# A change to a kernel

A Trainium2 kernel in raw Bass. Each change is traced through the code before it is run; then its result is given, and at the end why.

## The kernel

This version passes the check below. Parts that the changes do not touch are left out, as marked.

~~~python
from contextlib import ExitStack
import concourse.bass as bass
from concourse import mybir
F32 = mybir.dt.float32
F32R = mybir.dt.float32r
F16 = mybir.dt.float16
I32 = mybir.dt.int32
U32 = mybir.dt.uint32
ALU = mybir.AluOpType
ACT = mybir.ActivationFunctionType
AX = mybir.AxisListType
P = 128
EPS = 1e-5
def shapes_of(x, ssm_kernel, gate_w, w_gate):
    s = {}
    s["B"], s["CH"], s["L"] = x.shape
    s["H"] = ssm_kernel.shape[0]
    s["HD"] = s["CH"] // s["H"]
    s["E"], _, s["F"] = w_gate.shape
    s["LB"] = s["L"] // P
    s["HALVES"] = s["CH"] // P
    s["HEADS_PER_TILE"] = P // s["HD"]
    s["TOKENS"] = s["B"] * s["CH"]
    s["TILES"] = s["TOKENS"] // P
    return s
def identities(nc, s, ctx):
    ident = ctx.enter_context(nc.sbuf_tensor("ident", [P, P], F32))
    ident16 = ctx.enter_context(nc.sbuf_tensor("ident16", [P, P], F16))
    zeroed = ctx.enter_context(nc.semaphore("ident_zeroed"))
    drawn = ctx.enter_context(nc.semaphore("ident_drawn"))
    with nc.Block() as block:
        @block.gpsimd
        def _(pool):
            pool.memset(ident[:, :], 0.0).then_inc(zeroed, 1)
            pool.wait_ge(zeroed, 1)
            pool.affine_select(out=ident[:, :], in_=ident[:, :], compare_op=ALU.not_equal, fill=1.0,
                               base=0, pattern=[[-1, P]], channel_multiplier=1).then_inc(drawn, 1)
        @block.vector
        def _(dve):
            dve.wait_ge(drawn, 1)
            dve.tensor_copy(ident16[:, :], ident[:, :]).then_inc(zeroed, 1)
    s["passed"] = ctx.enter_context(nc.semaphore("waits_passed"))
    return ident, ident16
def pass_waits(eng, s):
    eng.sem_inc(s["passed"], 1)
def run_skewed(eng, tiles, stages, unroll=2, side=None, peeled=0):
    deepest = max(lag for lag, _ in stages)
    first = max(peeled, -(-deepest // unroll))
    for step in range(first * unroll):
        if side:
            side(step // unroll, step % unroll)
        for lag, stage in stages:
            if step >= lag:
                stage((step - lag) // unroll, (step - lag) % unroll)
    if first < tiles // unroll:
        with eng.Fori(first, tiles // unroll) as turn:
            for k in range(unroll):
                if side:
                    side(turn, k)
                for lag, stage in stages:
                    stage(turn + (k - lag) // unroll, (k - lag) % unroll)
    for step in range(tiles, tiles + deepest):
        if side and peeled * unroll >= tiles:
            side(step // unroll, step % unroll)
        for lag, stage in stages:
            if step - lag < tiles:
                stage((step - lag) // unroll, (step - lag) % unroll)
X_SCALE = 1024.0
PEAK = 16384.0
TINY = 1e-30
class SplitPieces:
    def __init__(self, nc, ctx, s, sources, parts, scales, piece_at, tag):
        self.s, self.sources, self.parts, self.scales = s, sources, parts, scales
        self.piece_at = piece_at
        self.F, self.L, self.LB, self.FB = s["F"], s["L"], s["LB"], s["FB"]
        sb = lambda n, sh: ctx.enter_context(nc.sbuf_tensor(tag + n, sh, F32))
        sem = lambda n: ctx.enter_context(nc.semaphore(tag + n))
        self.raw = sb("raw", [P, max(self.LB * self.F, self.FB * self.L)])
        self.peaks, self.peak, self.inv, self.scale = sb("peaks", [P, 2]), sb("peak", [P, 2]), sb("inv", [P, 1]), sb("scale", [P, 1])
        self.loaded, self.peaks_done, self.peak_done, self.chain = sem("loaded"), sem("peaks_done"), sem("peak_done"), sem("chain")
        self.scale_done, self.hi_done, self.lo_done = sem("scale_done"), sem("hi_done"), sem("lo_done")
    def views(self, kind, e):
        F, L, LB, FB = self.F, self.L, self.LB, self.FB
        last = F - (FB - 1) * P
        gu_hi, gu_lo, down_hi, down_lo = self.parts
        if kind < 2:
            at = slice(kind * F, (kind + 1) * F)
            raw = self.raw[:, 0:LB * F].rearrange("p (c f) -> p c f", f=F)
            return [(raw,) + tuple(a[:, bass.ds(e, 1), :, at].rearrange("p a c f -> p (a c) f") for a in (gu_hi, gu_lo))]
        raw = self.raw[:, 0:FB * L].rearrange("p (c l) -> p c l", l=L)
        return [(raw[:, 0:FB - 1, :],) + tuple(a[:, bass.ds(e, 1), 0:FB - 1, :].rearrange("p a c l -> p (a c) l")
                                               for a in (down_hi, down_lo)),
                (raw[0:last, FB - 1:FB, :],) + tuple(a[0:last, bass.ds(e, 1), FB - 1:FB, :].rearrange("p a c l -> p (a c) l")
                                                     for a in (down_hi, down_lo))]
    def pieces(self, what, turn, k):
        found = self.piece_at(what, turn, k)
        return [] if found is None else [(found[0], found[1], 3 * found[0] + found[1])]
    def load(self, eng, turn, k):
        for e, kind, n in self.pieces("load", turn, k):
            eng.wait_ge(self.lo_done, n + 1)
            pass_waits(eng, self.s)
            for (raw, _, _), src in zip(self.views(kind, e), self.sources(kind, e)):
                eng.dma_start(raw, src).then_inc(self.loaded, 16)
    def reduce(self, pool, turn, k):
        for e, kind, n in self.pieces("reduce", turn, k):
            pool.wait_ge(self.peaks_done, n + 1)
            pass_waits(pool, self.s)
            pool.partition_all_reduce(self.peak[:, :], self.peaks[:, :], P, bass.bass_isa.ReduceOp.max)\
                .then_inc(self.peak_done, 1)
    def high(self, act, turn, k):
        for e, kind, n in self.pieces("high", turn, k):
            act.wait_ge(self.scale_done, n + 1)
            for raw, hi, _ in self.views(kind, e):
                last = act.activation(hi, raw, ACT.Copy, scale=self.scale[0:raw.shape[0], :])
            last.then_inc(self.hi_done, 1)
    def peaks_of(self, dve, turn, k):
        if isinstance(turn, int) and turn == 0 and k == 0:
            dve.sem_inc(self.lo_done, 1)
        for e, kind, n in self.pieces("peaks", turn, k):
            dve.wait_ge(self.loaded, 64 * e + (16, 32, 64)[kind])
            if kind < 2:
                dve.memset(self.peaks[:, 1:2], 0.0)
            for m, (raw, _, _) in enumerate(self.views(kind, e)):
                last = dve.tensor_reduce(self.peaks[0:raw.shape[0], m:m + 1], raw, AX.XY, ALU.max, apply_absolute_value=True)
            last.then_inc(self.peaks_done, 1)
    def scale_of(self, dve, turn, k):
        for e, kind, n in self.pieces("scale", turn, k):
            dve.wait_ge(self.peak_done, n + 1)
            dve.tensor_tensor(self.peak[:, 0:1], self.peak[:, 0:1], self.peak[:, 1:2], ALU.max).then_inc(self.chain, 1)
            dve.wait_ge(self.chain, 2 * n + 1)
            dve.tensor_scalar(self.inv[:, :], self.peak[:, 0:1], TINY, 1.0 / PEAK, ALU.max, ALU.mult).then_inc(self.chain, 1)
            dve.wait_ge(self.chain, 2 * n + 2)
            dve.tensor_scalar(self.scales[:, bass.ds(e, 1), kind:kind + 1].rearrange("p a k -> p (a k)"), self.inv[:, :],
                              1.0 / X_SCALE if kind < 2 else 1.0, None, ALU.mult)
            dve.reciprocal(self.scale[:, :], self.inv[:, :]).then_inc(self.scale_done, 1)
    def low_of(self, dve, turn, k):
        for e, kind, n in self.pieces("low", turn, k):
            dve.wait_ge(self.hi_done, n + 1)
            for raw, hi, lo in self.views(kind, e):
                last = dve.scalar_tensor_tensor(lo, raw, self.scale[0:raw.shape[0], :], hi, ALU.mult, ALU.subtract)
            last.then_inc(self.lo_done, 1)
    def low(self, dve, turn, k):
        self.peaks_of(dve, turn, k)
        self.scale_of(dve, turn, k)
        self.low_of(dve, turn, k)
def pad_kernels(nc, s, ssm_kernel, dvec, kpad):
    L, H = s["L"], s["H"]
    with ExitStack() as c:
        kp = c.enter_context(nc.sbuf_tensor("kp", [H, P + L], F32))
        dcol = c.enter_context(nc.sbuf_tensor("dcol", [H, 1], F32))
        loaded, zeroed, added, stored = (c.enter_context(nc.semaphore(f"kp_{n}")) for n in ("loaded", "zeroed", "added", "stored"))
        block = c.enter_context(nc.Block())
        @block.sync
        def _(sp):
            sp.dma_start(kp[:, P:P + L], ssm_kernel).then_inc(loaded, 16)
            sp.dma_start(dcol[:, :], dvec.rearrange("(h a) -> h a", a=1)).then_inc(loaded, 16)
            sp.wait_ge(added, 1)
            sp.wait_ge(zeroed, 1)
            sp.dma_start(kpad[:, :], kp[:, :]).then_inc(stored, 16)
            sp.wait_ge(stored, 16)
        @block.vector
        def _(dve):
            dve.memset(kp[:, 0:P], 0.0).then_inc(zeroed, 1)
            dve.wait_ge(loaded, 32)
            dve.tensor_tensor(kp[:, P:P + 1], kp[:, P:P + 1], dcol[:, :], ALU.add).then_inc(added, 1)
def attention(nc, s, x, ctx_in, gate_w, kpad, x2_dram, xn_dram, xT_dram, xsort, logits, ident, shared_w):
    B, L, LB, H, HD, E, NT = (s[k] for k in ("B", "L", "LB", "H", "HD", "E", "SORTED_TILES"))
    NP = HD * (HD + 1) // 2
    FULL = HD // 2
    EXT = HD + FULL
    HB = B // 2
    ROWS = LB * B
    no = lambda pair, u: 2 * pair + u + 1
    with ExitStack() as c:
        sb = lambda n, sh, dt=F32: c.enter_context(nc.sbuf_tensor("a_" + n, sh, dt))
        psum = lambda n, sh: c.enter_context(nc.psum_tensor("a_" + n, sh, F32))
        sem = lambda n: c.enter_context(nc.semaphore("a_" + n))
# ... lines 178 to 209 left out
        block = c.enter_context(nc.Block())
        split = SplitPieces(nc, c, s, *shared_w, lambda what, turn, k: divmod(2 * turn + k, 3)
                            if isinstance(turn, int) and turn < 3 else None, "a_w_")
        def rows_of(a, pair, u):
            h = 2 * pair + u
            return a[:, bass.ds(HD * h, HD), :]
        @block.sync
        def _(sp):
            sp.dma_start(gate_sb[:, :, :], gate_w.rearrange("(a p) e -> p a e", p=P)).then_inc(gate_loaded, 16)
            def load_c(pair, u):
                sp.wait_ge(c_rev_done, no(pair, u))
                sp.dma_start(c_in[:, u, :], rows_of(ctx_in, pair, u)).then_inc(c_loaded[u], 16)
                sp.wait_ge(toep_lo_done, no(pair, u))
                src = bass.AP(kpad, (2 * pair + u) * (P + L) + 1, [[1, P], [1, L]])
                sp.dma_start(toep[:, u, :], src).then_inc(toep_loaded[u], 16)
                sp.wait_ge(q_done, no(pair, u))
                sp.dma_start(x_in[:, u, :], rows_of(x, pair, u)).then_inc(x_loaded[u], 16)
            def fill(pair, u):
                for k in range(2):
                    sp.dma_start(xsort[bass.ds((2 * (2 * pair + u) + k) * P, P), :], zero[:, :]).then_inc(filled, 16)
            def load_again(pair, u):
                sp.wait_ge(x2_done, no(pair, u))
                sp.dma_start(x_again[:, u, :], rows_of(x, pair, u)).then_inc(again_loaded[u], 16)
            def store_x2(pair, u):
                sp.wait_ge(x2_done, no(pair, u) + 2)
                pass_waits(sp, s)
                sp.dma_start(x2_dram[bass.ds((2 * pair + u) * P, P), :], x2[:, u, :]).then_inc(x2_stored[u], 16)
            def store_xn(pair, u):
                sp.wait_ge(xn_done, no(pair, u) + 2)
                pass_waits(sp, s)
                sp.dma_start(xn_dram[bass.ds((2 * pair + u) * P, P), :], xn[:, u, :]).then_inc(xn_stored[u], 16)
            def store_xT(pair, u):
                sp.wait_ge(xT_lo_done, no(pair, u) + 2)
                pass_waits(sp, s)
                sp.dma_start(xT_dram[bass.ds((2 * pair + u) * P, P), :], xT[:, u, :, :].rearrange("p a t -> p (a t)"))\
                  .then_inc(xT_stored[u], 16)
            sp.wait_ge(zeroed, 2)
            run_skewed(sp, H, [(0, load_c), (0, fill), (2, load_again), (5, store_x2), (5, store_xn), (7, store_xT)],
                       side=lambda turn, k: split.load(sp, turn, k))
            for t in range(2 * H, NT):
                sp.dma_start(xsort[t * P:(t + 1) * P, :], zero[:, :]).then_inc(filled, 16)
            sp.wait_ge(filled, 16 * NT)
            for u in range(2):
                sp.wait_ge(x2_stored[u], 16 * (H // 2 + 1))
                sp.wait_ge(xn_stored[u], 16 * (H // 2 + 1))
                sp.wait_ge(xT_stored[u], 16 * (H // 2 + 1))
        @block.gpsimd
        def _(pool):
            pool.memset(zero[:, :], 0.0).then_inc(zeroed, 1)
            pool.memset(power[:, :], -0.5).then_inc(zeroed, 1)
            for u in range(2):
                pool.sem_inc(x2_stored[u], 16)
                pool.sem_inc(xn_stored[u], 16)
                pool.sem_inc(xT_stored[u], 16)
            pool.sem_inc(toep_lo_done, 2)
            pool.sem_inc(kv_lo_done, 1)
            pool.sem_inc(halves_done, LB)
            pool.wait_ge(zeroed, 2)
            def rstd_of(which, moments_done, eps_done, rstd_done, done_before):
                def stage(pair, u):
                    n = no(pair, u)
                    pool.wait_ge(moments_done, n)
                    pass_waits(pool, s)
                    pool.tensor_scalar(var_eps[:, which, u, :], moments[:, which, u, 1:2], EPS, None, ALU.add)\
                        .then_inc(eps_done, 1)
                    pool.wait_ge(eps_done, n)
                    pool.tensor_tensor(rstd[:, which, u, :], var_eps[:, which, u, :], power[:, :], ALU.pow)\
                        .then_inc(rstd_done, 1)
                return stage
            def low(pair, u):
                n = no(pair, u)
                pool.wait_ge(toep_hi_done, n)
                pool.wait_ge(y_done, LB * n)
                pool.tensor_tensor(toep_lo[:, u, :], toep[:, u, :], toep_hi[:, u, :].bitcast(F32), ALU.subtract)\
                    .then_inc(toep_lo_done, 1)
                pool.wait_ge(kv_hi_done, n)
                pool.tensor_tensor(kv_lo[:, u, :, :], kv[:, :, :], kv_hi[:, u, :, :].bitcast(F32), ALU.subtract)\
                    .then_inc(kv_lo_done, 1)
            def add_halves(pair, u):
                h = 2 * pair + u
                pool.wait_ge(summed, no(pair, u))
                for lb in range(LB):
                    pool.wait_ge(prods_done, LB * h + lb + 1 + LB + 2)
                    pr = prods[:, lb, :, :, :].rearrange("p b s j -> p s b j")
                    pool.tensor_tensor(halves[:, u, lb, :, :].rearrange("p s (b j) -> p s b j", j=HD), pr[:, 0:FULL],
                                       pr[:, FULL:HD], ALU.add).then_inc(halves_done, 1)
            run_skewed(pool, H, [(4, rstd_of(1, n_moments, n_eps, n_rstd, None)),
                                 (1, rstd_of(0, q_moments, q_eps, q_rstd, None)), (1, low), (2, add_halves)],
                       side=lambda turn, k: split.reduce(pool, turn, k), peeled=3)
# ... lines 299 to 307 left out
            def turn(src, u):
                for lb in range(LB):
                    mm = pe.transpose(ps_in[:, lb * P:(lb + 1) * P], src(lb), ident[:, :])
                return mm
# ... lines 312 to 326 left out
                def stage(pair, u):
                    h = 2 * pair + u
                    pe.wait_ge(toep_lo_done, h + 1 + 2)
                    pe.wait_ge(kv_lo_done, h + 1 + 1)
                    for lb in lbs:
                        pe.wait_ge(prods_done, LB * h + lb + 1 + LB)
                        for half in range(2):
                            out = ps_y[lb % 2][:, half, 0:HB * NP]
                            for ib in range(lb + 1):
                                t = slice((lb - ib) * P, (lb - ib + 1) * P)
                                r = slice(ib * B + half * HB, ib * B + (half + 1) * HB)
                                for k, (w, m) in enumerate(((toep_hi, kv_hi), (toep_hi, kv_lo), (toep_lo, kv_hi))):
                                    mm = pe.matmul(out, w[:, u, t], m[:, u, r, :].rearrange("p b n -> p (b n)"),
                                                   start=(ib == 0 and k == 0), stop=(ib == lb and k == 2))
                        mm.then_inc(y_done, 1)
# ... lines 342 to 365 left out
            def q_stage(pair, u):
                last = isinstance(pair, int) and 2 * pair + u == H - 1
                (turn_last_q if last else turn_q)(pair, u)
# ... lines 369 to 371 left out
        def _(act):
            act.sem_inc(c_rev_done, 2)
            act.sem_inc(kext_done, 2)
            act.sem_inc(qext_done, 2)
            act.sem_inc(xnT_done, 2)
            def backwards(pair, u):
                act.wait_ge(c_loaded[u], 16 * pair + 16)
                act.wait_ge(c_turned, no(pair, u))
                whole = c_in[:, u, L - 1:L]
                act.activation(c_rev[:, u, :], bass.AP(whole.tensor, whole.offset, [whole.ap[0], [-1, L]]), ACT.Copy)\
                   .then_inc(c_rev_done, 1)
            def high(pair, u):
                n = no(pair, u)
                act.wait_ge(toep_loaded[u], 16 * pair + 16)
                act.wait_ge(y_done, LB * n)
                act.activation(toep_hi[:, u, :], toep[:, u, :], ACT.Copy).then_inc(toep_hi_done, 1)
                act.wait_ge(kv_done, n + 2)
                act.activation(kv_hi[:, u, :, :], kv[:, :, :], ACT.Copy).then_inc(kv_hi_done, 1)
            def extend(dst, src, u, done):
                rows = src[:, :].rearrange("p (r j) -> p r j", j=HD)
                act.activation(dst[:, u, :, 0:HD], rows, ACT.Copy)
                act.activation(dst[:, u, :, HD:EXT], rows[:, :, 0:FULL], ACT.Copy).then_inc(done, 1)
            def extend_k(pair, u):
                act.wait_ge(c_turned, no(pair, u) + 2)
                act.wait_ge(kv_done, no(pair, u))
                extend(kext, ps_in, u, kext_done)
            def extend_q(pair, u):
                act.wait_ge(q_turned, no(pair, u) + 2)
                act.wait_ge(prods_done, LB * (2 * pair + u) + 2)
                extend(qext, ps_in, u, qext_done)
            def keep_turned(pair, u):
                n = no(pair, u)
                act.wait_ge(xn_turned, n + 2)
                act.wait_ge(logits_done, n)
                act.wait_ge(xT_lo_done, n)
                act.activation(xnT[:, u, :], ps_t[:, :], ACT.Copy)
                act.wait_ge(xT_stored[u], 16 * pair + 16)
                act.activation(xT[:, u, 0, :], ps_t[:, :], ACT.Copy, scale=X_SCALE).then_inc(xnT_done, 1)
            run_skewed(act, H, [(0, backwards), (0, extend_k), (1, high), (5, keep_turned), (1, extend_q)],
                       side=lambda turn, k: split.high(act, turn, k))
        @block.vector
        def _(dve):
# ... lines 414 to 433 left out
            def read_x(pair, u):
                dve.wait_ge(x_loaded[u], 16 * pair + 16)
                statistics(0, x_in[:, u, :], u, no(pair, u), q_stats, q_moments)
            def products(pair, u):
# ... lines 438 to 440 left out
                ke = kext[:, u, :, :]
                first = bass.AP(ke.tensor, ke.offset, [ke.ap[0], [EXT, ROWS], [0, FULL], [1, HD]])
                second = bass.AP(ke.tensor, ke.offset, [ke.ap[0], [EXT, ROWS], [1, FULL], [1, HD]])
                dve.tensor_tensor(kv[:, :, 0:FULL * HD].rearrange("p r (d j) -> p r d j", d=FULL), first, second, ALU.mult)
                dve.tensor_tensor(kv[:, :, FULL * HD:NP], ke[:, :, 0:FULL], ke[:, :, FULL:HD], ALU.mult)\
                   .then_inc(kv_done, 1)
# ... lines 447 to 467 left out
            def weigh(lbs):
                def stage(pair, u):
                    h = 2 * pair + u
                    dve.wait_ge(qext_done, h + 1 + 2)
                    for lb in lbs:
                        m = LB * h + lb
                        y = ps_y[lb % 2][:, :, 0:HB * NP]
                        q = qext[:, u, lb * B:(lb + 1) * B, :]
                        pr = prods[:, lb, :, :, :]
                        dve.wait_ge(y_done, m + 1 + 2 * LB)
                        dve.wait_ge(halves_done, m + 1)
                        at = lambda a, off, outer, inner, dims: bass.AP(a.tensor, a.offset + off, [a.ap[0], [outer, 2], [inner, HB]] + dims)
                        yat = lambda off, dims: at(y, off, 512, NP, dims)
                        qat = lambda off, dims: at(q, off, EXT * HB, EXT, dims)
                        pat = lambda off, dims: at(pr, off, HD * HD * HB, HD * HD, dims)
                        dve.tensor_tensor(pat(0, [[HD, FULL], [1, HD]]), yat(0, [[HD, FULL], [1, HD]]),
                                          qat(0, [[1, FULL], [1, HD]]), ALU.mult)
                        dve.tensor_tensor(pat(FULL * HD + 1, [[HD + 1, FULL - 1], [1, HD]]),
                                          yat(HD, [[HD, FULL - 1], [1, HD]]),
                                          qat(0, [[0, FULL - 1], [1, HD]]), ALU.mult)
                        dve.tensor_tensor(pat(FULL * HD, [[HD + 1, FULL]]), yat(FULL * HD, [[1, FULL]]),
                                          qat(FULL, [[1, FULL]]), ALU.mult)
                        dve.tensor_tensor(pat(HD * HD - FULL, [[1, FULL]]), yat(FULL * HD, [[1, FULL]]),
                                          qat(0, [[1, FULL]]), ALU.mult).then_inc(prods_done, 1)
                return stage
            run_skewed(dve, H, [(1, products), (1, read_x), (4, add_x), (7, keep_logits), (2, weigh((0, 1))), (1, norm_q),
                                (4, norm_x2), (6, low_turned), (2, weigh((2, 3)))],
                       side=lambda turn, k: split.low(dve, turn, k))
def route(nc, s, logits, slots, tops, tile_expert, ident):
    TILES, E, NT = s["TILES"], s["E"], s["SORTED_TILES"]
    N = TILES * E
    with ExitStack() as c:
        sb = lambda n, sh, dt=F32: c.enter_context(nc.sbuf_tensor(n, sh, dt))
        sem = lambda n: c.enter_context(nc.semaphore(n))
# ... lines 502 to 505 left out
        equal = sb("r_equal", [P, TILES, E])
        first = sb("r_first", [P, TILES])
        chosen = sb("r_chosen", [P, 2, TILES, E])
        mask = sb("r_mask", [P, TILES, E])
        expert_no = sb("r_expert_no", [P, E])
        before = sb("r_before", [P, P])
# ... lines 512 to 526 left out
        ps = c.enter_context(nc.psum_tensor("r_ps", [P, 2, 512], F32))
        drawn, exp_done, exp_ready, step = sem("r_drawn"), sem("r_exp_done"), sem("r_exp_ready"), sem("r_step")
        mask_ready, counted = sem("r_mask_ready"), sem("r_counted")
        block = c.enter_context(nc.Block())
        @block.gpsimd
        def _(pool):
            kw = dict(allow_small_or_imprecise_dtypes=True)
            pool.iota(expert_no[:, :], [[1, E]], base=0, channel_multiplier=0, **kw).then_inc(drawn, 1)
            pool.iota(starts[:, :], [[P, TILES]], base=0, channel_multiplier=0, **kw).then_inc(drawn, 1)
            pool.iota(tile_no[:, :], [[1, NT]], base=0, channel_multiplier=0, **kw).then_inc(drawn, 1)
            pool.memset(ones[:, :], 1.0).then_inc(drawn, 1)
            pool.memset(goes_on[:, :, :], 1.0).then_inc(drawn, 1)
            pool.wait_ge(drawn, 5)
            pool.affine_select(out=before[:, :], in_=ones[:, :], compare_op=ALU.is_gt, fill=0.0, base=0,
                               pattern=[[1, P]], channel_multiplier=-1).then_inc(drawn, 1)
            pool.memset(goes_on[:, :, 0:1], 0.0).then_inc(drawn, 1)
        @block.scalar
        def _(act):
            act.wait_ge(exp_ready, 1)
            act.activation(scores[:, :, :], shifted[:, :, :], ACT.Exp).then_inc(exp_done, 1)
        @block.tensor
        def _(pe):
            pe.wait_ge(mask_ready, 1)
            m = mask[:, :, :].rearrange("p t e -> p (t e)")
            pe.matmul(ps[:, 0, 0:N], before[:, :], m, start=True, stop=True)
            pe.matmul(ps[:, 1, 0:N], ones[:, :], m, start=True, stop=True).then_inc(counted, 1)
        @block.vector
        def _(dve):
            done = [0]
            def then(ins):
                done[0] += 1
                ins.then_inc(step, 1)
                dve.wait_ge(step, done[0])
            each = lambda a: bass.AP(a.tensor, a.offset, [a.ap[0], [1, TILES], [0, E]])
            all_tiles = lambda a: bass.AP(a.tensor, a.offset, [a.ap[0], [0, TILES], [1, E]])
            then(dve.tensor_reduce(top[:, :], logits[:, :, :], AX.X, ALU.max))
            dve.tensor_tensor(shifted[:, :, :], logits[:, :, :], each(top[:, :]), ALU.subtract).then_inc(exp_ready, 1)
            dve.wait_ge(exp_done, 1)
            then(dve.tensor_reduce(top[:, :], scores[:, :, :], AX.X, ALU.add))
            then(dve.reciprocal(first[:, :], top[:, :]))
            then(dve.tensor_tensor(rest[:, :, :], scores[:, :, :], each(first[:, :]), ALU.mult))
            dve.wait_ge(drawn, 7)
            for k in range(2):
                then(dve.tensor_reduce(tops[:, k, :], rest[:, :, :], AX.X, ALU.max))
                then(dve.tensor_tensor(equal[:, :, :], rest[:, :, :], each(tops[:, k, :]), ALU.is_equal))
                then(dve.tensor_scalar(equal[:, :, :], equal[:, :, :], -float(E), float(E), ALU.mult, ALU.add))
                then(dve.tensor_tensor(equal[:, :, :], equal[:, :, :], all_tiles(expert_no[:, :]), ALU.add))
                then(dve.tensor_reduce(first[:, :], equal[:, :, :], AX.X, ALU.min))
                then(dve.tensor_tensor(chosen[:, k, :, :], all_tiles(expert_no[:, :]), each(first[:, :]), ALU.is_equal))
                if k == 0:
                    then(dve.scalar_tensor_tensor(rest[:, :, :], chosen[:, k, :, :], -4.0, rest[:, :, :], ALU.mult, ALU.add))
# ... lines 578 to 601 left out
def expert_tiles(nc, s, kind, first, pairs, weights, scales, ident, ident16, tag, rows, y_dram=None, x2_dram=None,
                 unroll=2, expert_of=None, xn_dram=None, xsort=None, slots=None, tops=None, routed_w=None, out=None):
    LB, F, L, FB, TILES, HD = s["LB"], s["F"], s["L"], s["FB"], s["TILES"], s["HD"]
    LAST = F - (FB - 1) * P
    gu_hi, gu_lo, down_hi, down_lo = weights
    routed, shared, last = kind == "routed", kind == "shared", kind == "last"
    tiles = 2 * pairs
    XSLOTS = 2 if routed else unroll // 2
    with ExitStack() as c:
        sb = lambda n, sh, dt=F32: c.enter_context(nc.sbuf_tensor(tag + n, sh, dt))
        psum = lambda n, sh, dt=F32: c.enter_context(nc.psum_tensor(tag + n, sh, dt))
        sem = lambda n: c.enter_context(nc.semaphore(tag + n))
# ... lines 614 to 617 left out
        h16 = sb("h16", [P, 2, 2, F], F16)
        hT = sb("hT", [P, 2, 2, FB, P], F16)
        y = sb("y", [P, 2, L])
        ps_gu = [psum(f"ps_gu{u}", [P, 2, 512]) for u in range(2)]
        ps_h = psum("ps_h", [P, 2, FB, P], F16)
        ps_y = psum("ps_y", [P, 2, 512])
        loaded = [sem(f"loaded{u}") for u in range(XSLOTS)]
        stored = [sem(f"stored{u}") for u in range(2)]
        gate_done, up_done = sem("gate_done"), sem("up_done")
        gated_done, hid_done, small, h_hi_done, h_lo_done = (sem(n) for n in ("gated_done", "hid_done", "small", "h_hi", "h_lo"))
        yscale_done = sem("yscale_done")
        h_turned, hT_done, down_done, y_done = sem("h_turned"), sem("hT_done"), sem("down_done"), sem("y_done")
        if routed:
            x = sb("x", [P, 2, L])
            ps_x = psum("ps_x", [P, LB * P])
            x_turned, xT_hi_done, xT_done = sem("x_turned"), sem("xT_hi_done"), sem("xT_done")
        else:
            x2 = sb("x2", [P, L])
            x2_loaded = sem("x2_loaded")
        if shared:
            SENDS = TILES * unroll // tiles
            rows_at = sb("rows_at", [P, 2, 2], U32)
            sent = [sem(f"sent{i}") for i in range(2)]
            rows_done = sem("rows_done")
            to_send = sb("to_send", [P, 2, L])
            to_send_loaded = [sem(f"to_send_loaded{i}") for i in range(2)]
            split = SplitPieces(nc, c, s, *routed_w, lambda what, turn, k: (turn, k // 2)
                                if k % 2 == (what in ("scale", "high", "low")) and not (isinstance(turn, int) and turn >= s["E"])
                                else None, tag + "w_")
        if last:
            order = []
            for step in range(tiles + 2):
                own = [first + (step - 3) // 2] if step % 2 and step >= 3 else []
                early = sum(t < first for _, t in order)
                order += [(step, t) for t in range(early, min(early + (0 if step == 0 else 2 - len(own)), first))]
                order += [(step, t) for t in own]
            assert sorted(t for _, t in order) == list(range(TILES))
            SL = 4
            r = sb("r", [P, SL, L])
            g = sb("g", [P, SL, 2, L])
            acc = sb("acc", [P, SL, L])
            o = sb("o", [P, SL, L])
            r_loaded, g_loaded, out_stored = ([sem(f"{n}{u}") for u in range(SL)] for n in ("r_loaded", "g_loaded", "out_stored"))
            first_done, out_done = sem("first_done"), sem("out_done")
        peeled = tiles // unroll if last else 0
        side = lambda eng, *works: lambda turn, k: [work(eng, turn, k) for work in works]
        block = c.enter_context(nc.Block())
        slot = lambda w: w % 2
        no = lambda turn, w: unroll * turn + w + 1
        pair_of = lambda turn, w: turn * (unroll // 2) + w // 2
        at_expert = lambda eng, turn, w: expert_of(eng, turn, w) if routed else w % 2
        x_slot = lambda w: w if routed else w // 2
        x_fills = lambda turn: turn + 1
        @block.sync
        def _(sp):
            def load(turn, w):
                if routed:
                    sp.wait_ge(x_turned, no(turn, w))
                    sp.dma_start(x[:, w, :], rows[bass.ds((unroll * turn + w) * P, P), :]).then_inc(loaded[w], 16)
                elif w % 2 == 0:
                    sp.wait_ge(up_done, unroll * turn + w + 2)
                    sp.dma_start(xT[:, w // 2, :, :, :].rearrange("p a b t -> p (a b t)"),
                                 rows[bass.ds((first + pair_of(turn, w)) * P, P), :]).then_inc(loaded[w // 2], 16)
            def load_to_send(turn, k):
                for i in range(SENDS):
                    if i * unroll // SENDS == k:
                        before = SENDS // 2 * turn + i // 2
                        if not (isinstance(turn, int) and before == 0):
                            sp.wait_ge(sent[i % 2], 32 * before)
                            pass_waits(sp, s)
                        sp.dma_start(to_send[:, i % 2, :], xn_dram[bass.ds((SENDS * turn + i) * P, P), :])\
                          .then_inc(to_send_loaded[i % 2], 16)
            def load_x2(turn, w):
                if not routed and w % 2 == 0:
                    sp.wait_ge(y_done, no(turn, w))
                    sp.dma_start(x2[:, :], x2_dram[bass.ds((first + pair_of(turn, w)) * P, P), :]).then_inc(x2_loaded, 16)
            def store(turn, w):
                if last or (shared and w % 2 == 0):
                    return
                sp.wait_ge(y_done, no(turn, w) + 2)
                pass_waits(sp, s)
                dst = y_dram[bass.ds((unroll * turn + w) * P, P), :] if routed else \
                    x2_dram[bass.ds((first + pair_of(turn, w)) * P, P), :]
                sp.dma_start(dst, y[:, w % 2, :]).then_inc(stored[w % 2], 16)
            def put_out(turn, k):
                for m, (step, t) in enumerate(order):
                    if step == unroll * turn + k - 1:
                        sp.wait_ge(out_done, m + 1)
                        sp.dma_start(out[:, t * HD:(t + 1) * HD, :], o[:, m % SL, :]).then_inc(out_stored[m % SL], 16)
            def load_rows(turn, k):
                for m, (step, t) in enumerate(order):
                    if t < first and max(step - 3, 0) == unroll * turn + k:
                        if m >= SL:
                            sp.wait_ge(first_done, m - SL + 1)
                        sp.dma_start(r[:, m % SL, :], x2_dram[t * P:(t + 1) * P, :]).then_inc(r_loaded[m % SL], 16)
            if last:
                run_skewed(sp, tiles, [(0, load), (1, load_x2)], unroll,
                           lambda turn, k: (put_out(turn, k), load_rows(turn, k)), peeled)
                put_out(tiles // unroll, 1)
                put_out(tiles // unroll, 2)
                for u in range(SL):
                    sp.wait_ge(out_stored[u], 16 * len(range(u, TILES, SL)))
            else:
                for u in range(2):
                    sp.sem_inc(stored[u], 16)
                run_skewed(sp, tiles, [(0, load), (0, load_to_send), (1, load_x2), (4, store)] if shared else [(0, load), (4, store)], unroll)
                for u in range(2):
                    if routed or u == 1:
                        sp.wait_ge(stored[u], 16 * (tiles // 2) + 16)
        @block.gpsimd
        def _(pool):
            def send(turn, k):
                for i in range(SENDS):
                    if i * unroll // SENDS != k:
                        continue
                    t = SENDS * turn + i
                    before = SENDS // 2 * turn + i // 2
                    if not (isinstance(turn, int) and before == 0):
                        pool.wait_ge(sent[i % 2], 32 * before)
                        pass_waits(pool, s)
                    pool.tensor_copy(rows_at[:, i % 2, :], slots[:, :, bass.ds(t, 1)].rearrange("p k a -> p (k a)"))\
                        .then_inc(rows_done, 1)
                    pool.wait_ge(rows_done, t + 1)
                    pool.wait_ge(to_send_loaded[i % 2], 16 * before + 16)
                    pass_waits(pool, s)
                    for n in range(2):
                        pool.indirect_dma_start(
                            out=xsort[:, :], out_offset=bass.IndirectOffsetOnAxis(ap=rows_at[:, i % 2, n:n + 1], axis=0),
                            in_=to_send[:, i % 2, :], in_offset=None).then_inc(sent[i % 2], 16)
            if shared:
                run_skewed(pool, tiles, [(0, send)], unroll, side(pool, split.load, split.reduce), 1)
                for i in range(2):
                    pool.wait_ge(sent[i], 32 * (TILES // 2))
            if last:
                for m, (_, t) in enumerate(order):
                    if m >= SL:
                        pool.wait_ge(out_done, m - SL + 1)
                    for k in range(2):
                        pool.indirect_dma_start(out=g[:, m % SL, k, :], out_offset=None, in_=y_dram[:, :],
                                                in_offset=bass.IndirectOffsetOnAxis(ap=slots[:, k, t:t + 1], axis=0))\
                            .then_inc(g_loaded[m % SL], 16)
        @block.tensor
        def _(pe):
            experts, down_expert = {}, {}
            def turn_x(turn, w):
                pe.wait_ge(loaded[w], 16 * x_fills(turn))
                pe.wait_ge(xT_done, no(turn, w) + 1)
                for lb in range(LB):
                    mm = pe.transpose(ps_x[:, lb * P:(lb + 1) * P], x[:, w, lb * P:(lb + 1) * P], ident[:, :])
                mm.then_inc(x_turned, 1)
            def project(w, k, done):
                e = experts[w % 2]
                out = ps_gu[w % 2][:, k, 0:F]
                for kb in range(LB):
                    for n, (a, b) in enumerate(((0, gu_hi), (0, gu_lo), (1, gu_hi))):
                        mm = pe.matmul(out, xT[:, x_slot(w), a, kb, :],
                                       b[:, bass.ds(e, 1), kb, k * F:(k + 1) * F].rearrange("p a f -> p (a f)"),
                                       start=(kb == 0 and n == 0), stop=(kb == LB - 1 and n == 2))
                mm.then_inc(done, 1)
            def gate(turn, w):
                experts[w % 2] = at_expert(pe, turn, w)
                if routed:
                    pe.wait_ge(xT_done, no(turn, w) + 2)
                elif w % 2 == 0:
                    pe.wait_ge(loaded[w // 2], 16 * x_fills(turn))
                pe.wait_ge(hid_done, no(turn, w))
                project(w, 0, gate_done)
            def up(turn, w):
                project(w, 1, up_done)
            def turn_h(turn, w):
                u = w % 2
                pe.wait_ge(h_lo_done, no(turn, w))
                pe.wait_ge(hT_done, no(turn, w) + 1)
                for part in range(2):
                    for fb in range(FB):
                        n = P if fb < FB - 1 else LAST
                        mm = pe.transpose(ps_h[0:n, part, fb, :], h16[:, u, part, fb * P:fb * P + n], ident16[:, :])
                mm.then_inc(h_turned, 1)
            def down(turn, w):
                u = w % 2
                e = at_expert(pe, turn, w)
                pe.wait_ge(hT_done, no(turn, w) + 2)
                pe.wait_ge(y_done, no(turn, w))
                for fb in range(FB):
                    n = P if fb < FB - 1 else LAST
                    for k, (a, b) in enumerate(((0, down_hi), (0, down_lo), (1, down_hi))):
                        mm = pe.matmul(ps_y[:, u, :], hT[0:n, u, a, fb, :],
                                       b[0:n, bass.ds(e, 1), fb, :].rearrange("p a f -> p (a f)"),
                                       start=(fb == 0 and k == 0), stop=(fb == FB - 1 and k == 2))
                mm.then_inc(down_done, 1)
            if routed:
                pe.sem_inc(x_turned, 2)
            run_skewed(pe, tiles, ([(0, turn_x)] if routed else []) + [(1, gate), (2, turn_h), (1, up), (2, down)], unroll)
        @block.scalar
        def _(act):
            def high_x(turn, w):
                act.wait_ge(x_turned, no(turn, w) + 2)
                act.wait_ge(up_done, no(turn, w))
                act.activation(xT[:, w, 0, :, :].rearrange("p b t -> p (b t)"), ps_x[:, :], ACT.Copy, scale=X_SCALE)\
                   .then_inc(xT_hi_done, 1)
            def swish(turn, w):
                u = w % 2
                e = at_expert(act, turn, w)
                act.wait_ge(gate_done, no(turn, w))
                act.wait_ge(hid_done, no(turn, w))
                act.activation(gated[:, u, :], ps_gu[u][:, 0, 0:F], ACT.Silu,
                               scale=scales[:, bass.ds(e, 1), 0:1].rearrange("p a k -> p (a k)")).then_inc(gated_done, 1)
            def high(turn, w):
                u = w % 2
                act.wait_ge(small, 3 * no(turn, w))
                act.wait_ge(h_turned, no(turn, w))
                act.activation(h16[:, u, 0, :], hid[:, u, :], ACT.Copy, scale=hscale[:, u, :]).then_inc(h_hi_done, 1)
            def keep_hT(turn, w):
                u = w % 2
                act.wait_ge(h_turned, no(turn, w) + 2)
                act.wait_ge(down_done, no(turn, w))
                act.activation(hT[:, u, :, 0:FB - 1, :], ps_h[:, :, 0:FB - 1, :], ACT.Copy)
                act.activation(hT[0:LAST, u, :, FB - 1, :], ps_h[0:LAST, :, FB - 1, :], ACT.Copy).then_inc(hT_done, 1)
            def result(turn, w):
                u = w % 2
                act.wait_ge(down_done, no(turn, w) + 2)
                act.wait_ge(yscale_done, no(turn, w))
                act.wait_ge(stored[u], 16 * turn + 16)
                act.activation(y[:, u, :], ps_y[:, u, :], ACT.Copy, scale=yscale[:, u, :]).then_inc(y_done, 1)
            act.sem_inc(hT_done, 2)
            if routed:
                act.sem_inc(y_done, 2)
            run_skewed(act, tiles, ([(0, high_x)] if routed else []) + [(2, keep_hT), (1, swish), (1, high)]
                       + ([(2, result)] if routed else []), unroll, side(act, split.high) if shared else None)
        @block.vector
        def _(dve):
            def low_x(turn, w):
                dve.wait_ge(xT_hi_done, no(turn, w))
                flat = lambda a: xT[:, w, a, :, :].rearrange("p b t -> p (b t)")
                dve.scalar_tensor_tensor(flat(1), ps_x[:, :], X_SCALE, flat(0), ALU.mult, ALU.subtract).then_inc(xT_done, 1)
            def hidden(turn, w):
                u = w % 2
                e = at_expert(dve, turn, w)
                n = no(turn, w)
                dve.wait_ge(up_done, n + (2 if routed else unroll))
                dve.wait_ge(gated_done, n)
                dve.scalar_tensor_tensor(hid[:, u, :], ps_gu[u][:, 1, 0:F],
                                         scales[:, bass.ds(e, 1), 1:2].rearrange("p a k -> p (a k)"),
                                         gated[:, u, :], ALU.mult, ALU.mult).then_inc(hid_done, 1)
                dve.wait_ge(hid_done, n + 2)
                dve.tensor_reduce(hpeak[:, u, :], hid[:, u, :], AX.X, ALU.max, apply_absolute_value=True).then_inc(small, 1)
                dve.wait_ge(small, 3 * n - 2)
                dve.tensor_scalar(hinv[:, u, :], hpeak[:, u, :], TINY, 1.0 / PEAK, ALU.max, ALU.mult).then_inc(small, 1)
                dve.wait_ge(small, 3 * n - 1)
                dve.reciprocal(hscale[:, u, :], hinv[:, u, :]).then_inc(small, 1)
                dve.wait_ge(y_done, n)
                dve.tensor_tensor(yscale[:, u, :], hinv[:, u, :],
                                  scales[:, bass.ds(e, 1), 2:3].rearrange("p a k -> p (a k)"), ALU.mult)\
                   .then_inc(yscale_done, 1)
                dve.wait_ge(h_hi_done, n)
                dve.scalar_tensor_tensor(h16[:, u, 1, :], hid[:, u, :], hscale[:, u, :], h16[:, u, 0, :], ALU.mult,
                                         ALU.subtract).then_inc(h_lo_done, 1)
            def put_together(m, t, base):
                dve.wait_ge(g_loaded[m % SL], 32 * (m // SL + 1))
                dve.scalar_tensor_tensor(acc[:, m % SL, :], g[:, m % SL, 0, :], tops[:, 0, t:t + 1], base, ALU.mult, ALU.add)\
                   .then_inc(first_done, 1)
                dve.wait_ge(first_done, m + 1)
                if m >= SL:
                    dve.wait_ge(out_stored[m % SL], 16 * (m // SL))
                dve.scalar_tensor_tensor(o[:, m % SL, :], g[:, m % SL, 1, :], tops[:, 1, t:t + 1], acc[:, m % SL, :],
                                         ALU.mult, ALU.add).then_inc(out_done, 1)
            def put_early(turn, k):
                for m, (step, t) in enumerate(order):
                    if t < first and step == unroll * turn + k:
                        dve.wait_ge(r_loaded[m % SL], 16 * sum(n % SL == m % SL and a < first for n, (_, a) in enumerate(order[:m + 1])))
                        put_together(m, t, r[:, m % SL, :])
            def result(turn, w):
                u = w % 2
                n = no(turn, w)
                dve.wait_ge(down_done, n + 2)
                dve.wait_ge(yscale_done, n)
                if u == 0:
                    dve.wait_ge(x2_loaded, 16 * pair_of(turn, w) + 16)
                    dve.wait_ge(y_done, n + 1)
                    src = x2[:, :]
                else:
                    dve.wait_ge(y_done, n + 1)
                    if shared:
                        dve.wait_ge(stored[1], 16 * pair_of(turn, w) + 16)
                    src = y[:, 0, :]
                dve.scalar_tensor_tensor(y[:, u, :], ps_y[:, u, :], yscale[:, u, :], src, ALU.mult, ALU.add)\
                   .then_inc(y_done, 1)
                if last and u == 1:
                    dve.wait_ge(y_done, n + 2)
                    t = first + pair_of(turn, w)
                    put_together([a for _, a in order].index(t), t, y[:, 1, :])
            dve.sem_inc(up_done, 2 if routed else unroll)
            dve.sem_inc(hid_done, 2)
            dve.sem_inc(h_turned, 2)
            dve.sem_inc(down_done, 2)
            if routed:
                dve.sem_inc(xT_done, 2)
                run_skewed(dve, tiles, [(0, low_x), (1, hidden)], unroll)
            else:
                dve.sem_inc(y_done, 2)
                low = [(0, lambda turn, w: split.low_of(dve, turn, w))] if shared else []
                run_skewed(dve, tiles, [(1, hidden), (2, result)] + low, unroll,
                           put_early if last else side(dve, split.peaks_of, split.scale_of), peeled)
def build(nc, x, ctx_in, ssm_kernel, dvec, gate_w, w_gate, w_up, w_down, sw_gate, sw_up, sw_down, out):
    s = shapes_of(x, ssm_kernel, gate_w, w_gate)
    B, L, LB, H, HD, E, F, TILES = (s[k] for k in ("B", "L", "LB", "H", "HD", "E", "F", "TILES"))
    s["FB"] = -(-F // P)
    s["SORTED_TILES"] = 2 * TILES + E
    s["LAST_TILES"] = TILES - 3 * E
    w = {"gate": w_gate, "up": w_up, "down": w_down, "s_gate": sw_gate, "s_up": sw_up, "s_down": sw_down}
    kpad = nc.dram_tensor("kpad", [H, P + L], F32)
    x2_dram = nc.dram_tensor("x2_rows", [s["TOKENS"], L], F32)
    xn_dram = nc.dram_tensor("xn_rows", [s["TOKENS"], L], F32)
    xT_dram = nc.dram_tensor("xT_rows", [s["TOKENS"], 2 * L], F16)
    xsort = nc.dram_tensor("x_sorted", [s["SORTED_TILES"] * P, L], F32)
    y_dram = nc.dram_tensor("y_sorted", [s["SORTED_TILES"] * P, L], F32)
    whole = (s["FB"] - 1) * P
    def in_parts(kind, w):
        if kind < 2:
            return [w.rearrange("(c p) f -> p c f", p=P)]
        return [w[0:whole, :].rearrange("(c p) l -> p c l", p=P), w[whole:F, :].rearrange("(c p) l -> p c l", c=1)]
    def shared_sources(kind, e):
        half = slice(e * F, (e + 1) * F)
        return in_parts(kind, sw_down[half, :] if kind == 2 else (sw_gate, sw_up)[kind][:, half])
    def routed_sources(kind, e):
        return in_parts(kind, (w_gate, w_up, w_down)[kind][bass.ds(e, 1), :, :].rearrange("a k n -> (a k) n"))
    with ExitStack() as c:
        sb = lambda n, sh, dt=F32: c.enter_context(nc.sbuf_tensor(n, sh, dt))
        ident, ident16 = identities(nc, s, c)
        logits = sb("logits", [P, TILES, E])
# ... lines 948 to 952 left out
        def split_buffers(ctx, tag, n):
            return tuple(ctx.enter_context(nc.sbuf_tensor(tag + m, sh, F16)) for m, sh in (
                ("gu_hi", [P, n, LB, 2 * F]), ("gu_lo", [P, n, LB, 2 * F]),
                ("down_hi", [P, n, s["FB"], L]), ("down_lo", [P, n, s["FB"], L])))
        pad_kernels(nc, s, ssm_kernel, dvec, kpad)
        with ExitStack() as a:
# ... lines 959 to 963 left out
            with ExitStack() as b:
                parts = split_buffers(b, "", E)
                expert_tiles(nc, s, "shared", 0, TILES - s["LAST_TILES"], shared_parts, shared_scales, tag="s_", rows=xT_dram,
                             x2_dram=x2_dram, unroll=6, xn_dram=xn_dram, xsort=xsort, slots=slots,
                             routed_w=(routed_sources, parts, scales), **common)
                expert_tiles(nc, s, "routed", 0, s["SORTED_TILES"] // 2, parts, scales, tag="e_", rows=xsort, y_dram=y_dram,
                             expert_of=lambda eng, pair, u: eng.value_load(tile_expert[0:1, bass.ds(2 * pair + u, 1)],
                                                                           min_val=0, max_val=E - 1), **common)
            expert_tiles(nc, s, "last", TILES - s["LAST_TILES"], s["LAST_TILES"], shared_parts, shared_scales, tag="l_",
                         rows=xT_dram, x2_dram=x2_dram, y_dram=y_dram, unroll=4, slots=slots, tops=tops, out=out, **common)
_INS = ["x", "ctx_2048", "L0_xattn_ssm_kernel", "L0_xattn_D", "L0_ffn_gate_w", "L0_ffn_w_gate", "L0_ffn_w_up",
        "L0_ffn_w_down", "L0_ffn_sw_gate", "L0_ffn_sw_up", "L0_ffn_sw_down"]
def kernel(**inputs):
# ... lines 977 to 982 left out
    for name in _INS:
        a = _np.ascontiguousarray(inputs[name])
        arrays[f"in_{name}"] = a
        args.append(nc.dram_tensor(f"in_{name}", a.shape, _mybir.dt.from_np(a.dtype), kind="ExternalInput").ap())
    shape = arrays["in_x"].shape
    args.append(nc.dram_tensor("out_0", shape, _mybir.dt.float32, kind="ExternalOutput").ap())
# ... lines 989 to 992 left out
~~~

## The check

Each version is built for the chip and then run in the instruction-level simulator with its race detector on. The run must end, and the outputs must be finite and agree with the reference within bounds. A version can fail by a data race, a semaphore race, a deadlock, NaN or inf, wrong values, a read of memory that it has not written, or a refusal by the build. The simulator fills memory that was never written with NaN and refuses most reads of bytes that still belong to an earlier tile.

## Change 1, to the kernel above

~~~diff
--- before.py
+++ after.py
@@ -60,8 +60,6 @@
                 for lag, stage in stages:
                     stage(turn + (k - lag) // unroll, (k - lag) % unroll)
     for step in range(tiles, tiles + deepest):
-        if side and peeled * unroll >= tiles:
-            side(step // unroll, step % unroll)
         for lag, stage in stages:
             if step - lag < tiles:
                 stage((step - lag) // unroll, (step - lag) % unroll)
@@ -642,17 +640,17 @@
             to_send = sb("to_send", [P, 2, L])
             to_send_loaded = [sem(f"to_send_loaded{i}") for i in range(2)]
             split = SplitPieces(nc, c, s, *routed_w, lambda what, turn, k: (turn, k // 2)
-                                if k % 2 == (what in ("scale", "high", "low")) and not (isinstance(turn, int) and turn >= s["E"])
+                                if k % 2 == (what in ("reduce", "scale", "high", "low")) and not (isinstance(turn, int) and turn >= s["E"])
                                 else None, tag + "w_")
         if last:
             order = []
             for step in range(tiles + 2):
                 own = [first + (step - 3) // 2] if step % 2 and step >= 3 else []
+                order += [(step, t) for t in own]
                 early = sum(t < first for _, t in order)
-                order += [(step, t) for t in range(early, min(early + (0 if step == 0 else 2 - len(own)), first))]
-                order += [(step, t) for t in own]
+                order += [(step, t) for t in range(early, min(early + 2 - len(own), first))]
             assert sorted(t for _, t in order) == list(range(TILES))
-            SL = 4
+            SL = 6
             r = sb("r", [P, SL, L])
             g = sb("g", [P, SL, 2, L])
             acc = sb("acc", [P, SL, L])
@@ -706,13 +704,13 @@
                         sp.dma_start(out[:, t * HD:(t + 1) * HD, :], o[:, m % SL, :]).then_inc(out_stored[m % SL], 16)
             def load_rows(turn, k):
                 for m, (step, t) in enumerate(order):
-                    if t < first and max(step - 3, 0) == unroll * turn + k:
+                    if t < first and max(step - 2, 0) == unroll * turn + k:
                         if m >= SL:
                             sp.wait_ge(first_done, m - SL + 1)
                         sp.dma_start(r[:, m % SL, :], x2_dram[t * P:(t + 1) * P, :]).then_inc(r_loaded[m % SL], 16)
             if last:
-                run_skewed(sp, tiles, [(0, load), (1, load_x2)], unroll,
-                           lambda turn, k: (put_out(turn, k), load_rows(turn, k)), peeled)
+                run_skewed(sp, tiles, [(0, load), (1, load_x2), (0, load_rows), (0, put_out)], unroll, None, peeled)
+                put_out(tiles // unroll, 0)
                 put_out(tiles // unroll, 1)
                 put_out(tiles // unroll, 2)
                 for u in range(SL):
@@ -842,8 +840,11 @@
             act.sem_inc(hT_done, 2)
             if routed:
                 act.sem_inc(y_done, 2)
-            run_skewed(act, tiles, ([(0, high_x)] if routed else []) + [(2, keep_hT), (1, swish), (1, high)]
-                       + ([(2, result)] if routed else []), unroll, side(act, split.high) if shared else None)
+            if routed:
+                run_skewed(act, tiles, [(0, high_x), (2, keep_hT), (1, swish), (1, high), (2, result)])
+            else:
+                beside = [(0, lambda turn, w: split.high(act, turn, w))] if shared else []
+                run_skewed(act, tiles, [(2, keep_hT), (1, swish)] + beside + [(1, high)], unroll)
         @block.vector
         def _(dve):
             def low_x(turn, w):
@@ -915,9 +916,9 @@
                 run_skewed(dve, tiles, [(0, low_x), (1, hidden)], unroll)
             else:
                 dve.sem_inc(y_done, 2)
-                low = [(0, lambda turn, w: split.low_of(dve, turn, w))] if shared else []
-                run_skewed(dve, tiles, [(1, hidden), (2, result)] + low, unroll,
-                           put_early if last else side(dve, split.peaks_of, split.scale_of), peeled)
+                beside = [put_early] if last else [lambda turn, w: split.peaks_of(dve, turn, w), lambda turn, w: split.low_of(dve, turn, w)]
+                run_skewed(dve, tiles, [(1, hidden), (2, result)] + [(0, work) for work in beside], unroll,
+                           side(dve, split.scale_of) if shared else None, peeled)
 def build(nc, x, ctx_in, ssm_kernel, dvec, gate_w, w_gate, w_up, w_down, sw_gate, sw_up, sw_down, out):
     s = shapes_of(x, ssm_kernel, gate_w, w_gate)
     B, L, LB, H, HD, E, F, TILES = (s[k] for k in ("B", "L", "LB", "H", "HD", "E", "F", "TILES"))
~~~

### Trace

1. The diff, hunk by hunk.
   - `run_skewed`: the tail loop no longer calls `side`.
   - Shared `piece_at`: "reduce" moves from even to odd `k`.
   - `order`: own tiles come before early ones within a step, and step 0 now gets two early tiles. `SL` goes 4 to 6, which sizes `r`, `g`, `acc`, `o` and the semaphores `r_loaded`, `g_loaded`, `out_stored`.
   - SP in "last": the lead of `load_rows` goes from 3 steps to 2. `load_rows` and `put_out` become lag-0 stages after the loads, and `put_out(tiles // unroll, 0)` is added.
   - ACT: `split.high` moves from side to a stage between `swish` and `high`. Routed uses the default unroll.
   - DVE: `put_early` becomes a stage. In shared, `scale_of` stays a side, and `peaks_of` and `low_of` become stages after `result`.

2. Sizes. The input shapes are not printed, so they are inferred. A row tile holds `B*HD` = 128 rows, so TILES = H. LB is 4 (`weigh((0, 1))`, `weigh((2, 3))`), so L = 512. The shared call has 3E pairs, 6E steps with unroll 6, hence E turns of 3 pieces. E = 8 and TILES = 32 fit `N = TILES * E` in one bank. Then first = 24, the last call has 16 steps with unroll 4 and peeled 4, and SENDS = 4.

3. Who loses the tail side? The old guard needed `peeled * unroll >= tiles`. Attention's Pool has 3 * 2 = 6 against 32, and shared has 6 against 48, so neither ever ran it. Only "last" did: SP at step 16 and DVE at steps 16 and 17. The question is whether any early tile or output falls there.
   New order: early counts after steps 0, 1, 2 are 2, 4, 6. Step 3 gives own tile 24 and one early (7). After that, even steps add two and odd steps one: 9, 10, 12, 13, 15, 16, 18, 19, 21, 22, and 24 at step 14. Step 15 has only own tile 30 and step 17 only own tile 31. `put_early` as a lag-0 stage runs at steps 0 to 15, so all 24 run. The `assert` holds with 32 entries.

4. Does execution order still match `m`? `put_together` waits `first_done >= m + 1`, so DVE must meet entries in order. At step 3 the stages are `hidden` tile 2, `result` tile 1 (pair 0, so t = 24, m = 6), then `put_early` with m = 7. Own first, early second matches the new `order`. At step 17 `result` handles tile 15, t = 31. The order agrees throughout.

5. Outputs. `put_out` at step j stores entries of order step j - 1. The loop's lag-0 stage covers j = 0 to 15, that is order steps up to 14. The three explicit calls have `unroll * turn + k - 1` = 15, 16, 17. Step 15's entry is one that the old tail side stored, now named explicitly. All 32 stores are issued once, and the final waits use `len(range(u, TILES, SL))` with the new SL, totals 6, 6, 5, 5, 5, 5.

6. Slots of `r`. At j = 0, `load_rows` loads order steps 0 to 2, m = 0 to 5: six slots, no wait. At j = 1 it loads m = 7 after `first_done >= 2`, so m = 1 has read slot 1. In general, step j + 2 reaches m up to 2j + 5 while two entries per step last, and waits `first_done >= 2j`, which DVE reaches in step j - 1. Could that lock? DVE step j - 1 needs rows loaded at SP step j - 3, x2 from SP step j - 2, and `out_stored` for m - 6, whose order step is j - 4 and which is stored at SP step j - 3. At the start, DVE step 3 with m = 6 needs m = 0 stored, and SP step 1 does that after DVE step 0. Every arrow points backward; the cycle does not exist.

7. Reuse of `g`, `acc`, `o`. Pool gathers m only after `out_done >= m - 5`, so the two reads of slot `g` by m - 6 are finished. DVE's `g_loaded` wait for m therefore also implies that m - 6 has finished reading `acc`. `o` waits `out_stored[m % SL] >= 16 * (m // SL)`, and one store per slot is in flight, so the count cannot be met by another store. Each `r_loaded` slot likewise has one load in flight: a reload follows `first_done`, which follows the earlier landing. The Trainium skill's page on DMA says that two in-flight DMAs on one semaphore can meet a wait early; that case is excluded for `r` and `o`. Both `g` gathers are awaited together at a full multiple of 32.

8. Space: two more slots at 5 * 2 KiB add 20 KiB, to 60 KiB. With F at most 512, shared weights take at most 48 KiB and the other printed tiles of this call about 14 KiB. The routed parts belong to `b`, already closed. That is far under the usable size; PSUM is unchanged.

9. Shared pieces, Pool. At k = 0 load piece 0 and send, at k = 1 reduce piece 0 and send, at k = 2 load piece 1, and so on; n = 3 * turn + k // 2. Load n waits `lo_done >= n + 1`. The seed is made in `peaks_of` when the turn is the integer 0 and k is 0. Does the stage still get integers? DVE has first = max(0, 1) = 1, so step 0 calls `(0 - 0) // 6` = 0 in Python; seeded.

10. Does moving reduce behind a send lock Pool? Reduce 0 at Pool step 1 waits for DVE step 0's `peaks_of`, which waits only for load 0 at Pool step 0. A send waits for `to_send_loaded`, issued by SP in the same step, and SP waits for `sent` from three steps earlier (steps 3, 4, 6, 7 wait for 0, 1, 3, 4). SP's other waits are on `up_done` and `y_done` from earlier steps, for instance `load_x2` for tile s - 1 needs results through tile s - 3, DVE step s - 1. DVE's `stored[1]` at step 2p + 3 needs the store SP issues at that same step, whose waits reach DVE step 2p + 2 only. No loop forms.

11. ACT against DVE at an odd step. DVE: `scale_of`, `hidden`, `result`, `low_of`. ACT: `keep_hT`, `swish`, `split.high`, `high`. `hidden` needs `gated_done` from `swish` and `h_hi_done` from `high`, and `high` is queued behind `split.high`. `split.high` waits `scale_done`, which DVE issues before `hidden`. `low_of` comes last and waits `hi_done`, issued before `high`. Had `scale_of` moved behind `hidden`, this would lock; it stayed a side, so it does not.

12. Buffers of the split. At an even step, `peaks_of` n overwrites `peaks` only after `peak_done` for n - 1 was awaited by `scale_of` n - 1. `raw` is reloaded after `lo_done`, and low follows `hi_done`, so its readers are finished. Reduce n overwrites `peak` after `peaks_done` n, which is later than scale n - 1 through `lo_done` and the load. `scale` is rewritten for n + 1 after low n. Lag-0 stages run through step 47, so piece 23 (turn 7, k = 5) is lowered in the loop's final step.

13. Remaining pieces. The routed ACT call drops `unroll`, whose default 2 equals routed's own. `beside` holds bound methods in lambdas with no late-bound loop variable. The attention split has its own `piece_at` and still uses `low`, unchanged.

14. Weighing: no fault was found. The riskiest change is `split.high` ahead of `high` on ACT, closed by `side(dve, split.scale_of)` preceding `hidden`. Next is the shortened row lead, closed by `SL = 6` and `first_done, m - SL + 1`. The forecast is a pass, with a small reserve for the inferred sizes.

Verdict before the run: it passes the check (chance of passing: 89 in 100).

### Result

The version passed the check.

## Why change 1 passed

A near version deadlocked:

~~~text
DeadlockException: Deadlock detected!
simulate(): machine quiescent with 5 timeline(s) still parked — deadlock:
  Core 0: DVE waits for an instruction of its own.
  The program has branches, so an instruction said to be still to come may never run.
  Core 0: DVE is stuck at I-6636 (EventSemaphore, just before kernel.py:883): l_first_done (Sem251) is 7 and must be >= 8. DVE I-6640 (TensorScalarPtr, kernel.py:878) would add 1, but comes 3 instructions after this wait, on the same engine; 24 more instructions would add to it.
[cut]
~~~

From that version to this one:

~~~diff
--- before.py
+++ after.py
@@ -647,7 +647,7 @@
             for step in range(tiles + 2):
                 own = [first + (step - 3) // 2] if step % 2 and step >= 3 else []
+                order += [(step, t) for t in own]
                 early = sum(t < first for _, t in order)
                 order += [(step, t) for t in range(early, min(early + 2 - len(own), first))]
-                order += [(step, t) for t in own]
             assert sorted(t for _, t in order) == list(range(TILES))
             SL = 6
~~~

One place easily broken was the order in which DVE numbers its work in the "last" call. `put_together` waits `first_done >= m + 1` right after its own increment, so entries of `order` must be executed in index order on DVE. The change moves `put_early` from a side, which runs before the stages, to a lag-0 stage listed after `result`. In an odd step, `result` therefore finishes its own tile first and `put_early` follows. The line `order += [(step, t) for t in own]`, now placed before the early entries, gives the own tile the lower `m` and keeps numbering and execution alike.

The near version appends the own tiles last. At step 3 the early tile would then be m = 6 and the own tile m = 7, while DVE still runs the own tile first. With six increments from steps 0 to 2, its `acc` operation raises `l_first_done` to 7, and its wait asks for 8. The missing increment is the early tile's, later on the same DVE queue; the message says exactly this: 7, must be >= 8, the adder 3 instructions after the wait. The rule comes from the code and the message: an in-order engine cannot pass a wait that only its own later instruction can satisfy.

The trace in hindsight. The forecast was right. Step 4 decided it: own tile m = 6 first, early m = 7 second, matching the new `order`; the near version's run confirms that this is the line at stake. Step 14 ranks `split.high` as "The riskiest change" and leaves the entry order of step 4 out of its risks; the near run shows that one misplaced line there deadlocks. Step 1 says that `low_of` becomes a stage after `result`; it already was one, as `low`, and only `peaks_of` became one. Step 6 says "m up to 2j + 5", which holds from j = 0 through j = 12 (m = 29), and the waits it derives stand. Steps 2 and 8 rest on sizes inferred from the printed code, since the input shapes are not printed; the message's count bears out 32 entries (7 done, 1 named, 24 more). The pass settles the doubts over the row lead, the shared order on ACT and space in the simulator and the build; no chip run is shown.

To carry over. When a change moves work from before an engine's stages to after them, and that work waits on a shared counter by list index, check that the list's order within each step still equals the engine's execution order.
